# Replacing the rolled steady-state loop of the batch pipeline with one fully unrolled Python loop, shared by all five engine programs

A Trainium2 kernel in raw Bass, reviewed for correctness before it was run.

## The reference

~~~python
import numpy as np
import jax
import jax.numpy as jnp
def _softmax(x, axis=-1):
    return jax.nn.softmax(x, axis=axis)
def _gelu(x):
    return jax.nn.gelu(x, approximate=True)
def _silu(x):
    return jax.nn.silu(x)
def _sigmoid(x):
    return jax.nn.sigmoid(x)
def _layernorm(x, axis=-1, eps=1e-05):
    m = jnp.mean(x, axis=axis, keepdims=True)
    v = jnp.var(x, axis=axis, keepdims=True)
    return (x - m) / jnp.sqrt(v + eps)
def _scatter_add(tgt, idx, src, axis=0):
    return tgt.at[idx].add(src)
def _segment_sum(src, seg, n):
    return jax.ops.segment_sum(src, seg, n)
kernel_name = 'mk_decoder_postln_d1_seqx_r4_1c386c'
def setup_inputs(seed: int=0):
    np.random.seed(seed)
    _w = jnp.asarray
    def _rec_inputs():
        import jax
        import jax.numpy as jnp
        _rk = jax.random.key(seed)
        x = -0.0002928 + 1 * jax.random.normal(jax.random.fold_in(_rk, 1), (16, 256, 256), jnp.float32)
        _lenS = 256 - jax.random.randint(jax.random.fold_in(_rk, 7), (16,), 0, max(1, 256 // 4) + 1, jnp.int32)
        _lenS2 = 256 - jax.random.randint(jax.random.fold_in(_rk, 8), (16,), 0, max(1, 256 // 4) + 1, jnp.int32)
        _ctx_1024P = jax.random.normal(jax.random.fold_in(_rk, 11), (16, 16, 256), jnp.float32)
        _ctx_1024c = jax.random.dirichlet(jax.random.fold_in(_rk, 511), 0.3 * jnp.ones((16,), jnp.float32), (16, 256))
        _ctx_1024t = jnp.einsum('bsk,bkd->bsd', _ctx_1024c, _ctx_1024P)
        _ctx_1024t = _ctx_1024t * jax.lax.rsqrt(jnp.mean(jnp.square(_ctx_1024t)) + 1e-12) * 0.953939
        ctx_1024 = -1.39393e-06 + 0.999914 * (_ctx_1024t + 0.3 * jax.random.normal(jax.random.fold_in(_rk, 611), (16, 256, 256), jnp.float32))
        return (x, ctx_1024)
    x, ctx_1024 = _rec_inputs()
    def _L0_attn_setup():
        import jax, jax.numpy as jnp
        import numpy as np
        D_MODEL = 256
        NHEAD = 16
        MAX_LEN = 512
        B, L = (2, 512)
        key = jax.random.key(seed)
        ks = jax.random.split(key, 6)
        s = 0.02
        inp = {'queries': jax.random.normal(ks[0], (B, L, D_MODEL), dtype=jnp.float32), 'Wq': jax.random.normal(ks[1], (D_MODEL, D_MODEL), dtype=jnp.float32) * s, 'bq': jnp.zeros((D_MODEL,), dtype=jnp.float32), 'Wk': jax.random.normal(ks[2], (D_MODEL, D_MODEL), dtype=jnp.float32) * s, 'bk': jnp.zeros((D_MODEL,), dtype=jnp.float32), 'Wv': jax.random.normal(ks[3], (D_MODEL, D_MODEL), dtype=jnp.float32) * s, 'bv': jnp.zeros((D_MODEL,), dtype=jnp.float32), 'Wo': jax.random.normal(ks[4], (D_MODEL, D_MODEL), dtype=jnp.float32) * s, 'bo': jnp.zeros((D_MODEL,), dtype=jnp.float32)}
        m = jnp.arange(2 * MAX_LEN - 1, dtype=jnp.float32)
        pb_row = -jnp.abs(MAX_LEN - 1 - m) / MAX_LEN
        inp['pos_bias'] = jnp.tile(pb_row[None, :], (NHEAD, 1))
        return inp
    _L0_attn_all = _L0_attn_setup()
    _L0_attn_in = {k: v for k, v in _L0_attn_all.items() if k in ('Wq', 'bq', 'Wk', 'bk', 'Wv', 'bv', 'Wo', 'bo', 'pos_bias')}
    del _L0_attn_all
    def _L0_xattn_setup():
        import jax, jax.numpy as jnp
        import numpy as np
        B, S, H, NH = (2, 512, 256, 4)
        DH = H // NH
        EPS = 1e-06
        def _parallel_stabilized(qh, kh, vh, ig, fg):
            log_fg = jax.nn.log_sigmoid(fg)
            cs = jnp.cumsum(log_fg, axis=2)
            ltr = jnp.tril(jnp.ones((qh.shape[2], qh.shape[2]), dtype=bool))
            log_fg_mat = jnp.where(ltr, cs - jnp.swapaxes(cs, 2, 3), -jnp.inf)
            log_D = log_fg_mat + jnp.swapaxes(ig, 2, 3)
            max_log_D = jnp.max(log_D, axis=-1, keepdims=True)
            D = jnp.exp(log_D - max_log_D)
            qk = jnp.einsum('bhsd,bhtd->bhst', qh, kh) / jnp.sqrt(jnp.float32(DH))
            C = qk * D
            normalizer = jnp.maximum(jnp.abs(jnp.sum(C, axis=-1, keepdims=True)), jnp.exp(-max_log_D))
            return jnp.einsum('bhst,bhtd->bhsd', C / (normalizer + EPS), vh)
        key = jax.random.key(seed)
        ks = jax.random.split(key, 6)
        q = jax.random.normal(ks[0], (B, S, H), dtype=jnp.float32)
        k = jax.random.normal(ks[1], (B, S, H), dtype=jnp.float32)
        v = jax.random.normal(ks[2], (B, S, H), dtype=jnp.float32)
        igate_kernel = jax.random.normal(ks[3], (3 * H, NH), dtype=jnp.float32) * 0.02
        fgate_kernel = jax.random.normal(ks[4], (3 * H, NH), dtype=jnp.float32) * 0.02
        igate_bias = jax.random.normal(ks[5], (NH,), dtype=jnp.float32) * 0.1
        fgate_bias = jnp.linspace(3.0, 6.0, NH, dtype=jnp.float32)
        outnorm_scale = jnp.ones((H,), dtype=jnp.float32)
        return {'q': q, 'k': k, 'v': v, 'igate_kernel': igate_kernel, 'igate_bias': igate_bias, 'fgate_kernel': fgate_kernel, 'fgate_bias': fgate_bias, 'outnorm_scale': outnorm_scale}
    _L0_xattn_all = _L0_xattn_setup()
    _L0_xattn_in = {k: v for k, v in _L0_xattn_all.items() if k in ('igate_kernel', 'igate_bias', 'fgate_kernel', 'fgate_bias', 'outnorm_scale')}
    del _L0_xattn_all
    def _L0_ffn_setup():
        import jax, jax.numpy as jnp
        import numpy as np
        HIDDEN = 256
        INNER = 1024
        def _weight_quant(w):
            scale = 1.0 / jnp.clip(jnp.mean(jnp.abs(w)), 1e-05)
            wq = jnp.clip(jnp.round(w * scale), -1.0, 1.0) / scale
            return w + jax.lax.stop_gradient(wq - w)
        def _act_quant(x):
            scale = 127.0 / jnp.clip(jnp.max(jnp.abs(x), axis=-1, keepdims=True), 1e-05)
            xq = jnp.clip(jnp.round(x * scale), -128.0, 127.0) / scale
            return x + jax.lax.stop_gradient(xq - x)
        def _bitlinear(x, w):
            return jnp.einsum('bsi,oi->bso', _act_quant(x), _weight_quant(w))
        key = jax.random.key(seed)
        k0, k1, k2, k3 = jax.random.split(key, 4)
        x = jax.random.normal(k0, (4, 512, HIDDEN), dtype=jnp.float32)
        w_gate = jax.random.normal(k1, (INNER, HIDDEN), dtype=jnp.float32) / np.sqrt(HIDDEN)
        w_up = jax.random.normal(k2, (INNER, HIDDEN), dtype=jnp.float32) / np.sqrt(HIDDEN)
        w_down = jax.random.normal(k3, (HIDDEN, INNER), dtype=jnp.float32) / np.sqrt(INNER)
        return {'x': x, 'w_gate': w_gate, 'w_up': w_up, 'w_down': w_down}
    _L0_ffn_all = _L0_ffn_setup()
    _L0_ffn_in = {k: v for k, v in _L0_ffn_all.items() if k in ('w_gate', 'w_up', 'w_down')}
    del _L0_ffn_all
    return {'x': x, 'ctx_1024': ctx_1024, 'L0_attn_Wq': _L0_attn_in['Wq'], 'L0_attn_bq': _L0_attn_in['bq'], 'L0_attn_Wk': _L0_attn_in['Wk'], 'L0_attn_bk': _L0_attn_in['bk'], 'L0_attn_Wv': _L0_attn_in['Wv'], 'L0_attn_bv': _L0_attn_in['bv'], 'L0_attn_Wo': _L0_attn_in['Wo'], 'L0_attn_bo': _L0_attn_in['bo'], 'L0_attn_pos_bias': _L0_attn_in['pos_bias'], 'L0_xattn_igate_kernel': _L0_xattn_in['igate_kernel'], 'L0_xattn_igate_bias': _L0_xattn_in['igate_bias'], 'L0_xattn_fgate_kernel': _L0_xattn_in['fgate_kernel'], 'L0_xattn_fgate_bias': _L0_xattn_in['fgate_bias'], 'L0_xattn_outnorm_scale': _L0_xattn_in['outnorm_scale'], 'L0_ffn_w_gate': _L0_ffn_in['w_gate'], 'L0_ffn_w_up': _L0_ffn_in['w_up'], 'L0_ffn_w_down': _L0_ffn_in['w_down']}
def reference(x, ctx_1024, L0_attn_Wq, L0_attn_bq, L0_attn_Wk, L0_attn_bk, L0_attn_Wv, L0_attn_bv, L0_attn_Wo, L0_attn_bo, L0_attn_pos_bias, L0_xattn_igate_kernel, L0_xattn_igate_bias, L0_xattn_fgate_kernel, L0_xattn_fgate_bias, L0_xattn_outnorm_scale, L0_ffn_w_gate, L0_ffn_w_up, L0_ffn_w_down):
    import jax
    import jax.numpy as jnp
    def _L0_attn_ref(queries, Wq, bq, Wk, bk, Wv, bv, Wo, bo, pos_bias):
        import jax, jax.numpy as jnp
        import numpy as np
        D_MODEL = 256
        NHEAD = 16
        MAX_LEN = 512
        B, L = (2, 512)
        Bq, L1, D = queries.shape
        L2 = L1
        H = NHEAD
        Dh = D // H
        q = queries @ Wq.T + bq
        k = queries @ Wk.T + bk
        v = queries @ Wv.T + bv
        q = q.reshape(Bq, L1, H, Dh).transpose(0, 2, 1, 3)
        k = k.reshape(Bq, L2, H, Dh).transpose(0, 2, 1, 3)
        v = v.reshape(Bq, L2, H, Dh).transpose(0, 2, 1, 3)
        idx = jnp.arange(L1)[:, None] - jnp.arange(L2)[None, :] + (L2 - 1)
        attn_mask = pos_bias[:, idx]
        scale = 1.0 / jnp.sqrt(jnp.asarray(Dh, dtype=q.dtype))
        scores = jnp.einsum('bhqd,bhkd->bhqk', q, k) * scale + attn_mask[None]
        attn = jax.nn.softmax(scores, axis=-1)
        heads = jnp.einsum('bhqk,bhkd->bhqd', attn, v)
        out = heads.transpose(0, 2, 1, 3).reshape(Bq, L1, D)
        return out @ Wo.T + bo
    def _L0_xattn_ref(q, k, v, igate_kernel, igate_bias, fgate_kernel, fgate_bias, outnorm_scale):
        import jax, jax.numpy as jnp
        import numpy as np
        B, S, H, NH = (2, 512, 256, 4)
        DH = H // NH
        EPS = 1e-06
        def _parallel_stabilized(qh, kh, vh, ig, fg):
            log_fg = jax.nn.log_sigmoid(fg)
            cs = jnp.cumsum(log_fg, axis=2)
            ltr = jnp.tril(jnp.ones((qh.shape[2], qh.shape[2]), dtype=bool))
            log_fg_mat = jnp.where(ltr, cs - jnp.swapaxes(cs, 2, 3), -jnp.inf)
            log_D = log_fg_mat + jnp.swapaxes(ig, 2, 3)
            max_log_D = jnp.max(log_D, axis=-1, keepdims=True)
            D = jnp.exp(log_D - max_log_D)
            qk = jnp.einsum('bhsd,bhtd->bhst', qh, kh) / jnp.sqrt(jnp.float32(DH))
            C = qk * D
            normalizer = jnp.maximum(jnp.abs(jnp.sum(C, axis=-1, keepdims=True)), jnp.exp(-max_log_D))
            return jnp.einsum('bhst,bhtd->bhsd', C / (normalizer + EPS), vh)
        Bq, Sq, Hq = q.shape
        x = jnp.concatenate([q, k, v], axis=-1)
        ig = x @ igate_kernel + igate_bias
        fg = x @ fgate_kernel + fgate_bias
        ig = jnp.transpose(ig, (0, 2, 1))[..., None]
        fg = jnp.transpose(fg, (0, 2, 1))[..., None]
        qh = jnp.transpose(q.reshape(Bq, Sq, NH, DH), (0, 2, 1, 3))
        kh = jnp.transpose(k.reshape(Bq, Sq, NH, DH), (0, 2, 1, 3))
        vh = jnp.transpose(v.reshape(Bq, Sq, NH, DH), (0, 2, 1, 3))
        h = _parallel_stabilized(qh, kh, vh, ig, fg)
        mean = jnp.mean(h, axis=-1, keepdims=True)
        var = jnp.mean((h - mean) ** 2, axis=-1, keepdims=True)
        h_norm = (h - mean) * jax.lax.rsqrt(var + 1e-05)
        h_norm = h_norm * outnorm_scale.reshape(1, NH, 1, DH)
        out = jnp.transpose(h_norm, (0, 2, 1, 3)).reshape(Bq, Sq, Hq)
        return out
    def _L0_ffn_ref(x, w_gate, w_up, w_down):
        import jax, jax.numpy as jnp
        import numpy as np
        HIDDEN = 256
        INNER = 1024
        def _weight_quant(w):
            scale = 1.0 / jnp.clip(jnp.mean(jnp.abs(w)), 1e-05)
            wq = jnp.clip(jnp.round(w * scale), -1.0, 1.0) / scale
            return w + jax.lax.stop_gradient(wq - w)
        def _act_quant(x):
            scale = 127.0 / jnp.clip(jnp.max(jnp.abs(x), axis=-1, keepdims=True), 1e-05)
            xq = jnp.clip(jnp.round(x * scale), -128.0, 127.0) / scale
            return x + jax.lax.stop_gradient(xq - x)
        def _bitlinear(x, w):
            return jnp.einsum('bsi,oi->bso', _act_quant(x), _weight_quant(w))
        gate = jax.nn.silu(_bitlinear(x, w_gate))
        up = _bitlinear(x, w_up)
        return _bitlinear(gate * up, w_down)
    x = _layernorm(x + _L0_attn_ref(x, L0_attn_Wq, L0_attn_bq, L0_attn_Wk, L0_attn_bk, L0_attn_Wv, L0_attn_bv, L0_attn_Wo, L0_attn_bo, L0_attn_pos_bias), axis=-1)
    x = _layernorm(x + _L0_xattn_ref(x, ctx_1024, ctx_1024, L0_xattn_igate_kernel, L0_xattn_igate_bias, L0_xattn_fgate_kernel, L0_xattn_fgate_bias, L0_xattn_outnorm_scale), axis=-1)
    x = _layernorm(x + _L0_ffn_ref(x, L0_ffn_w_gate, L0_ffn_w_up, L0_ffn_w_down), axis=-1)
    return x
_drawn_inputs = setup_inputs
def setup_inputs(seed=0):
    import zlib
    import numpy as np
    out = dict(_drawn_inputs(seed))
    spreads = {'L0_attn_bq': (0.0, 0.8),
     'L0_attn_bk': (0.0, 0.8),
     'L0_attn_bv': (0.0, 0.1),
     'L0_attn_bo': (0.0, 0.1),
     'L0_xattn_outnorm_scale': (1.0, 0.2)}
    factors = {'L0_attn_Wq': 8.0,
     'L0_attn_Wk': 8.0,
     'L0_attn_Wv': 7.395,
     'L0_attn_pos_bias': 8.0,
     'L0_xattn_igate_bias': 8.0}
    for name, (base, spread) in spreads.items():
        noise = np.random.default_rng([zlib.crc32(name.encode()), seed]).standard_normal(out[name].shape)
        drawn = base * np.exp(spread * noise) if base else spread * noise
        out[name] = jnp.asarray(drawn.astype(out[name].dtype))
    for name, factor in factors.items():
        out[name] = (out[name] * factor).astype(out[name].dtype)
    return out
~~~

## The kernel before

This version passed the check below.

Parts that the change does not touch are left out, as marked.

~~~python
import concourse.bass as bass
import concourse.mybir as mybir
from contextlib import ExitStack
F32 = mybir.dt.float32
BF16 = mybir.dt.bfloat16
ALU = mybir.AluOpType
ACT = mybir.ActivationFunctionType
AX = mybir.AxisListType
B, S, D = 16, 256, 256
NH, DH = 16, 16
XH, XD = 4, 64
FI = 1024
P = 128
TT = S // P
KT = D // P
FT = FI // P
NG, GH = 4, 4
LEAD = 4
NEG_LEAD = 2
RING = 8
MAGIC = 12582912.0
LOW = -3.0e38
Q_PARTS = (0, 1, 0, 1, 2, 0)
K_PARTS = (0, 0, 1, 1, 0, 2)
KS_ROWS = DH * len(Q_PARTS)
class Signal:
    def __init__(self, sem, per_batch):
        self.sem, self.n = sem, per_batch
    def at(self, batch, k):
        return batch * self.n + k
def wait(eng, signal, batch, k):
    value = signal.at(batch, k)
    if isinstance(value, int) and value <= 0:
        return
    eng.wait_ge(signal.sem, value)
def build(nc, x, ctx, Wq, bq, Wk, bk, Wv, bv, Wo, bo, pos_bias, ig_w, ig_b, fg_w, fg_b, norm_w,
          w_gate, w_up, w_down, out):
    es = ExitStack()
    with es:
        def sb(name, shape, dt=F32):
            return es.enter_context(nc.sbuf_tensor(name, shape, dt))
        def sig(name, per_batch=1):
            return Signal(es.enter_context(nc.semaphore(name)), per_batch)
        ident = sb("ident", [P, P])
        ident_b = sb("ident_b", [P, P], BF16)
        causal = sb("causal", [P, P], BF16)
        magic = sb("magic", [P, 1])
        zeros = sb("zeros", [P, 1])
        minus_half = sb("minus_half", [P, 8])
        xhead_sel = sb("xhead_sel", [96, XH, P], BF16)
        bias = sb("bias", [P, TT, NH, S])
        wqT, wkT, wvT, woT = (sb(n, [P, KT, D]) for n in ("wqT", "wkT", "wvT", "woT"))
        bqk = sb("bqk", [P, 2, KT])
        bv_bc, bo_bc, nw_bc = sb("bv_bc", [P, D]), sb("bo_bc", [P, D]), sb("nw_bc", [P, D])
        gate_w = sb("gate_w", [P, 6, 64])
        gate_b = sb("gate_b", [64, 1])
        wg, wu = sb("wg", [P, KT, FI], BF16), sb("wu", [P, KT, FI], BF16)
        wd = sb("wd", [P, FT, D], BF16)
        w_abs = sb("w_abs", [P, 4])
        w_mean = sb("w_mean", [P, 4])
        w_inv = sb("w_inv", [P, 4])
        w_gu = sb("w_gu", [P, 4])
        xin = sb("xin", [P, 2, TT, D])
        xT = sb("xT", [P, KT, S])
        qk_f = sb("qk_f", [P, 2, KT, S])
        parts = sb("parts", [P, 3, 2, KT, S], BF16)
        qs = [sb(f"qs{i}", [KS_ROWS, NH, S], BF16) for i in range(2)]
        ks = [sb(f"ks{i}", [KS_ROWS, NH, S], BF16) for i in range(2)]
        va = [sb(f"va{i}", [P, TT, NH, 32]) for i in range(2)]
        sc = sb("sc", [P, RING, TT, S])
        pr = sb("pr", [P, RING, TT, S])
        mx = sb("mx", [P, RING, TT])
        oT = sb("oT", [P, NG, S])
        xb = sb("xb", [P, TT, D])
        rec = sb("rec", [P, TT, NH])
        y1 = sb("y1", [P, TT, D])
        st = sb("st", [P, 3, TT, 6])
        mv = sb("mv", [P, 3, TT, 2])
        ve = sb("ve", [P, 3, TT])
        rs = sb("rs", [P, 3, TT])
        x1 = sb("x1", [P, 2, TT, D])
        x1T = sb("x1T", [P, KT, S])
        attT = x1T
        cx = sb("cx", [P, TT, D + XD])
        cxT = sb("cxT", [P, KT, S])
        gt = sb("gt", [64, S])
        sp = sb("sp", [64, S])
        cs = sb("cs", [XH, S])
        am = sb("am", [64, S])
        mm = sb("mm", [XH, 2, S])
        md = sb("md", [XH, S], BF16)
        ms = sb("ms", [96, S], BF16)
        aT = sb("aT", [P, TT, XH])
        emT = sb("emT", [P, 2, TT, XH])
        dT = sb("dT", [P, 2, 3 * P])
        cT = sb("cT", [P, 2, 3 * P])
        cv = sb("cv", [P, TT, XH, XD + 1])
        nrm = sb("nrm", [P, 8, TT, XH])
        att = sb("att", [P, TT, D])
        hst = sb("hst", [P, TT, XH, 6])
        hmv = sb("hmv", [P, TT, XH, 2])
        y2 = sb("y2", [P, TT, D])
        x2 = sb("x2", [P, TT, D])
        fs = sb("fs", [P, 8, TT])
        xr = att
        xq = sb("xq", [P, TT, D], BF16)
        xqT = sb("xqT", [P, KT, S], BF16)
        th = sb("th", [P, 2, 512])
        h = sb("h", [P, TT, FI])
        hs = sb("hs", [P, 6, TT])
        hq = sb("hq", [P, TT, FI], BF16)
        hqT = th[:, :, :].rearrange("p a c -> p (a c)").bitcast(BF16).rearrange("p (t j q) -> p t j q", t=TT, j=FT)
        y3 = sb("y3", [P, TT, D])
        nb = sb("nb", [P, 2, TT])
        shift = sb("shift", [P, 2, 2, TT])
        ot = hq[:, :, :].rearrange("p t i -> p (t i)").bitcast(F32)[:, 0:TT * D].rearrange("p (t d) -> p t d", t=TT)
        wst = sc[:, :, :, :].rearrange("p r t k -> p (r t k)")
        ones = cxT[:, 0, 0:P]
        rows = [th[0:1, 0, 0:D], th[0:1, 0, D:2 * D], th[0:1, 1, 0:D], th[0:1, 1, D:2 * D], y1[0:1, 0, :]]
        rows_p = [ot[0:1, i, :] for i in range(2)]
        wst2 = pr[:, :, :, :].rearrange("p r t k -> p (r t k)")
        w_rows = (wst[:, 0:2048], wst[:, 2048:4096], wst2[:, 2048:4096])
        pb = [es.enter_context(nc.psum_tensor(n, [P, 512], F32))
              for n in ("pS0", "pS1", "pT0", "pT1", "pO", "pA", "pB", "pC")]
        pS, pT, pO, shared = pb[0:2], pb[2:4], pb[4], pb[5:8]
        g_set = sig("g_set")
        d_w = sig("d_w")
        d_wf = [sig(f"d_wf{i}") for i in range(3)]
        d_bias = sig("d_bias")
        d_small = sig("d_small")
        a_set = sig("a_set")
        v_set = sig("v_set")
        p_set = sig("p_set")
        x_in = sig("x_in", 16)
        pj_xT = sig("pj_xT")
        xT_sb = sig("xT_sb")
        pj_q, pj_k, pj_v = sig("pj_q"), sig("pj_k"), sig("pj_v")
        q_f, k_f = sig("q_f"), sig("k_f")
        v_sb = sig("v_sb")
        split = sig("split", 8)
        stack = sig("stack", 16 * 12)
        s_ps = sig("s_ps", NH)
        s_mx = sig("s_mx", NH * TT)
        neg_a, neg_g = sig("neg_a", NH), sig("neg_g", NH)
        t_ps, p_sb = sig("t_ps", NH), sig("p_sb", NH)
        o_ps, o_sb = sig("o_ps", NG), sig("o_sb", NG)
        ott, att_v, attT_ps, attT_sb = sig("ott", 2), sig("att_v", 4), sig("attT_ps"), sig("attT_sb")
        xb_in, xb_g = sig("xb_in", 16), sig("xb_g")
        wo_ps, ln1, x1_a = sig("wo_ps"), sig("ln1", 5), sig("x1_a", TT)
        rs_g = [sig(f"rs_g{i}", n) for i, n in enumerate((4, 4, 2))]
        c_in = sig("c_in", 16 * TT)
        cxT_ps, cxT_sb, x1T_ps, x1T_sb = sig("cxT_ps"), sig("cxT_sb"), sig("x1T_ps"), sig("x1T_sb")
        gt_ps, gt_a, gt_v, ms_a = sig("gt_ps"), sig("gt_a", 4), sig("gt_v", 9), sig("ms_a")
        am_ps, am_a = sig("am_ps"), sig("am_a", 2)
        ar_ps, qk_ps, d_sb, c_sb, cv_ps, cv_sb = (sig("ar_ps", XH), sig("qk_ps", XH), sig("d_sb", 2 * XH),
                                                 sig("c_sb", XH), sig("cv_ps", XH), sig("cv_sb", XH))
        gn_v, gn_g, ln2, x2_a = sig("gn_v", 31), sig("gn_g", 4), sig("ln2", 4), sig("x2_a", TT)
        fq_v, xr_a = sig("fq_v", 7), sig("xr_a", TT)
        xq_ps, xq_sb = sig("xq_ps"), sig("xq_sb")
        g_ps, u_ps, th_a, h_v = sig("g_ps", 4), sig("u_ps", 4), sig("th_a", 4), sig("h_v", 8)
        hs_v, hr_a, hq_g = sig("hs_v", 12), sig("hr_a", 2), sig("hq_g", 2)
        hq_ps, hq_sb = sig("hq_ps", 2), sig("hq_sb", 2)
        y_ps, y_v, ln3, out_g = sig("y_ps", 2), sig("y_v", 2), sig("ln3", 4), sig("out_g", 3)
        o_out = sig("o_out", 16)
        passed = {e.engine: sig(f"passed_{n}") for n, e in
                  (("pe", nc.tensor), ("dve", nc.vector), ("pool", nc.gpsimd))}
        uses = [
            ("u2", 3, h_v, 6), ("g3", 3, h_v, 7), ("u3", 3, h_v, 8), ("ar0", 2, d_sb, 2), ("qk0", 2, c_sb, 1),
            ("ar1", 2, d_sb, 4), ("qk1", 2, c_sb, 2), ("ar2", 2, d_sb, 6), ("qk2", 2, c_sb, 3), ("cv0", 2, cv_sb, 1),
            ("cv1", 2, cv_sb, 2), ("cv2", 2, cv_sb, 3), ("ar3", 2, d_sb, 8), ("qk3", 2, c_sb, 4),
            ("ott0", 1, att_v, 3), ("ott1", 1, att_v, 4), ("cv3", 2, cv_sb, 4), ("attT", 1, attT_sb, 1),
            ("wo", 1, ln1, 1), ("hq0", 3, hq_sb, 1), ("cxT", 1, cxT_sb, 1), ("hq1", 3, hq_sb, 2), ("v", -1, v_sb, 1),
            ("y0", 3, y_v, 1), ("x1T", 1, x1T_sb, 1), ("y1", 3, y_v, 2), ("xT", -2, xT_sb, 1), ("gates", 1, gt_a, 1),
            ("q", -2, q_f, 1), ("k", -2, k_f, 1), ("xqT", 2, xq_sb, 1), ("g0", 2, h_v, 1), ("u0", 2, h_v, 2),
            ("g1", 2, h_v, 3), ("u1", 2, h_v, 4), ("g2", 2, h_v, 5), ("am", 1, am_a, 2),
        ]
        names = [u[0] for u in uses]
        def bank_of(name):
            return shared[names.index(name) % len(shared)]
        def live(batch):
            return not isinstance(batch, int) or 0 <= batch < B
        def lease(eng, name, batch):
            n = names.index(name)
            it = batch + uses[n][1]
            for back in range(1, 2 * len(uses)):
                i, m = (it, n - back) if back <= n else (it - 1, n - back + len(uses))
                if m < 0:
                    break
                other, behind, freed, k = uses[m]
                if bank_of(other) is bank_of(name) and live(i - behind):
                    wait(eng, freed, i - behind, k)
                    break
            return bank_of(name)
        block = es.enter_context(nc.Block())
        def apart(eng):
            eng.sem_inc(passed[eng.engine].sem, 1)
        def iterations(eng, body):
            for b in range(-1, 4):
                body(b)
            with eng.Fori(2, B // 2 - 1) as pair:
                body(pair * 2, 0)
                body(pair * 2 + 1, 1)
            for b in range(B - 2, B + 4):
                body(b)
        G_ALL = 21
        V_ROWS = 11
        V_BC = V_ROWS + 5
        V_ABS = V_BC + 3
        V_TERN = V_ABS + 2 + 6
        V_SCALES = V_TERN + 4
        V_ALL = V_SCALES + 6
        tern = [h[:, 0, :].bitcast(BF16), h[:, 1, :].bitcast(BF16), hq[:, :, :].rearrange("p t i -> p (t i)")]
        @block.sync
        def _(sp):
            for i, w in enumerate((Wq, Wk, Wv, Wo)):
                sp.dma_start(wst2[:, i * 512:(i + 1) * 512].rearrange("p (t d) -> p t d", t=KT),
                             w.rearrange("(t p) d -> p t d", p=P)).then_inc(d_w.sem, 16)
            sp.dma_start(xin[:, 0, :, :], x[0].rearrange("(t p) d -> p t d", p=P)).then_inc(x_in.sem, 16)
            for i, r in enumerate((bq, bk, bv, bo, norm_w)):
                sp.dma_start(rows[i], r.rearrange("(a d) -> a d", a=1)).then_inc(d_small.sem, 16)
            sp.wait_ge(g_set.sem, 5)
            for part, (w, b_) in enumerate(((ig_w, ig_b), (fg_w, fg_b))):
                sp.dma_start(gate_w[:, :, 32 * part:32 * part + XH],
                             w.rearrange("(k p) h -> p k h", p=P)).then_inc(d_small.sem, 16)
                sp.dma_start(gate_b[32 * part:32 * part + XH, :],
                             b_.rearrange("(h a) -> h a", a=1)).then_inc(d_small.sem, 16)
            for i, w in enumerate((w_gate, w_up)):
                sp.dma_start(wst[:, i * 2048:(i + 1) * 2048].rearrange("p (t d) -> p t d", t=FT),
                             w.rearrange("(t p) d -> p t d", p=P)).then_inc(d_wf[i].sem, 16)
            sp.dma_start(wst2[:, 2048:4096].rearrange("p (t d) -> p t d", t=KT),
                         w_down.rearrange("(t p) d -> p t d", p=P)).then_inc(d_wf[2].sem, 16)
            for half in range(2):
                for t in range(TT):
                    src = bass.AP(tensor=pos_bias.tensor, offset=half * 8 * 1023 + t * P + S - 1 - (S - 1),
                                  ap=[[1, P], [1023, 8], [1, S]])
                    sp.dma_start(bias[:, t, half * 8:half * 8 + 8, :], src).then_inc(d_bias.sem, 16)
            def load_stack(n, par, which):
                if not live(n):
                    return
                st_, order = ((qs, Q_PARTS), (ks, K_PARTS))[which]
                wait(sp, split, n, 4 * which + 4)
                if which == 0:
                    wait(sp, s_ps, n - 2, NH)
                for g, part in enumerate(order):
                    dst = st_[par][16 * g:16 * g + 16, :, :].rearrange("r (h m) c -> r h (m c)", m=KT)
                    src = parts[:, part, which, :, :].rearrange("p m c -> p (m c)")
                    sp.dma_start(dst, src).then_inc(stack.sem, 16)
            def load_x(n, par):
                if live(n) and not (isinstance(n, int) and n == 0):
                    wait(sp, x_in, n - 1, 16)
                    wait(sp, pj_xT, n - 2, 1)
                    sp.dma_start(xin[:, par, :, :], x[n].rearrange("(t p) d -> p t d", p=P))\
                        .then_inc(x_in.sem, 16)
            def load_ctx(c):
                if live(c):
                    wait(sp, cv_ps, c - 1, XH)
                    for t in range(TT):
                        sp.dma_start(cx[:, t, 0:D], ctx[c][t * P:t * P + P, :])\
                            .then_inc(c_in.sem, 16)
            def load_residual(b):
                if live(b):
                    wait(sp, ln1, b - 1, 1)
                    sp.dma_start(xb[:], x[b].rearrange("(t p) d -> p t d", p=P)).then_inc(xb_in.sem, 16)
            def store(e):
                if live(e):
                    wait(sp, out_g, e, 3)
                    sp.dma_start(out[e].rearrange("(t p) d -> p t d", p=P), ot).then_inc(o_out.sem, 16)
            def body(b, par=None):
                par = b % 2 if par is None else par
                n2, n, c, d = b + 2, b + 1, b - 1, b - 4
                store(d)
                load_ctx(c)
                load_x(n2, par)
                load_stack(n, 1 - par, 0)
                load_stack(n, 1 - par, 1)
                load_residual(b)
            body(-2)
            iterations(sp, body)
            wait(sp, o_out, B, 0)
        @block.gpsimd
        def _(pool):
            def step(ins):
                ins.then_inc(g_set.sem, 1)
            step(pool.memset(ident[:], 0.0))
            step(pool.memset(ident_b[:], 0.0))
            step(pool.memset(causal[:], 0.0))
            step(pool.memset(gate_w[:], 0.0))
            step(pool.memset(gate_b[:], 0.0))
            pool.wait_ge(g_set.sem, 3)
            for t in (ident, ident_b):
                step(pool.affine_select(out=t[:], in_=t[:], compare_op=ALU.not_equal, fill=1.0, base=0,
                                        pattern=[[-1, P]], channel_multiplier=1))
            step(pool.affine_select(out=causal[:], in_=causal[:], compare_op=ALU.is_ge, fill=-1.0e30, base=0,
                                    pattern=[[1, P]], channel_multiplier=-1))
            step(pool.memset(ones, 1.0))
            step(pool.memset(zeros[:], 0.0))
            step(pool.memset(minus_half[:], -0.5))
            step(pool.memset(xhead_sel[:], 0.0))
            step(pool.memset(ms[:], 0.0))
            step(pool.memset(am[:], 0.0))
            for i in range(2):
                step(pool.memset(va[i][:], 1.0))
            step(pool.memset(cx[:], 1.0))
            pool.wait_ge(g_set.sem, 12)
            n = 17
            for off in (0, 32, 64):
                n += 1
                step(pool.affine_select(out=xhead_sel[:], in_=xhead_sel[:], compare_op=ALU.not_equal, fill=-1.0,
                                        base=-off, pattern=[[-1, XH], [0, P]], channel_multiplier=1))
                pool.wait_ge(g_set.sem, n)
            step(pool.memset(magic[:], MAGIC))
            def rstd(batch, which):
                if not live(batch):
                    return
                ready, k = ((ln1, 5), (ln2, 4), (ln3, 4))[which]
                wait(pool, ready, batch, k)
                apart(pool)
                pool.tensor_scalar(ve[:, which, :], mv[:, which, :, 1], 1e-5, None, ALU.add)\
                    .then_inc(rs_g[which].sem, 1)
                if which < 2:
                    pool.tensor_scalar(shift[:, which, 0, :], mv[:, which, :, 0], -1.0, 0.0, ALU.mult, ALU.add)\
                        .then_inc(rs_g[which].sem, 1)
                    wait(pool, (x1_a, x2_a)[which], batch - 1, TT)
                wait(pool, rs_g[which], batch, 1)
                pool.tensor_tensor(rs[:, which, :], ve[:, which, :], minus_half[:, 0:TT], ALU.pow)\
                    .then_inc(rs_g[which].sem, 1)
                if which < 2:
                    wait(pool, rs_g[which], batch, 3)
                    pool.tensor_tensor(shift[:, which, 1, :], shift[:, which, 0, :], rs[:, which, :], ALU.mult)\
                        .then_inc(rs_g[which].sem, 1)
            def split_high(n, which):
                if not live(n):
                    return
                src = qk_f[:, which, :, :]
                wait(pool, (q_f, k_f)[which], n, 1)
                if which == 0:
                    wait(pool, stack, n - 1, 16 * 12)
                apart(pool)
                pool.tensor_scalar(parts[:, 0, which, :, :], src, 1.0, 0.0, ALU.mult, ALU.add).then_inc(split.sem, 1)
                wait(pool, split, n, 4 * which + 1)
                pool.tensor_tensor(src, src, parts[:, 0, which, :, :], ALU.subtract).then_inc(split.sem, 1)
            def split_low(n, which):
                if not live(n):
                    return
                src = qk_f[:, which, :, :]
                wait(pool, split, n, 4 * which + 2)
                apart(pool)
                pool.tensor_scalar(parts[:, 1, which, :, :], src, 1.0, 0.0, ALU.mult, ALU.add).then_inc(split.sem, 1)
                wait(pool, split, n, 4 * which + 3)
                pool.tensor_tensor(parts[:, 2, which, :, :], src, parts[:, 1, which, :, :], ALU.subtract)\
                    .then_inc(split.sem, 1)
            def negated(b, s):
                if not live(b):
                    return
                lin = b * NH + s
                pool.wait_ge(s_mx.sem, TT * (lin + 1))
                apart(pool)
                pool.tensor_scalar(sc[:, s % RING, 1, :], sc[:, s % RING, 1, :], -1.0, mx[:, s % RING, 1:2],
                                   ALU.mult, ALU.add).then_inc(neg_g.sem, 1)
            def inner_quantised(f, t):
                if not live(f):
                    return
                wait(pool, hr_a, f, t + 1)
                wait(pool, hq_ps, f - 1, t + 1)
                wait(pool, o_out, f - 1, 16)
                apart(pool)
                for j in range(2):
                    ins = pool.tensor_scalar(hq[:, t, j * 512:j * 512 + 512], h[:, t, j * 512:j * 512 + 512], 1.0,
                                             -MAGIC, ALU.mult, ALU.add)
                ins.then_inc(hq_g.sem, 1)
            def output(e):
                if not live(e):
                    return
                wait(pool, rs_g[2], e, 2)
                apart(pool)
                pool.tensor_scalar(nb[:, 0, :], mv[:, 2, :, 0], -1.0, 0.0, ALU.mult, ALU.add).then_inc(out_g.sem, 1)
                wait(pool, out_g, e, 1)
                pool.tensor_tensor(nb[:, 1, :], nb[:, 0, :], rs[:, 2, :], ALU.mult).then_inc(out_g.sem, 1)
                wait(pool, out_g, e, 2)
                wait(pool, o_out, e - 1, 16)
                apart(pool)
                for t in range(TT):
                    ins = pool.tensor_scalar(ot[:, t, :], y3[:, t, :], rs[:, 2, t:t + 1], nb[:, 1, t:t + 1],
                                             ALU.mult, ALU.add)
                ins.then_inc(out_g.sem, 1)
            def head_rstd(f):
                if not live(f):
                    return
                wait(pool, gn_v, f, 22)
                apart(pool)
                pool.tensor_scalar(nrm[:, 6, :, :], nrm[:, 5, :, :], 1e-5, None, ALU.add).then_inc(gn_g.sem, 1)
                wait(pool, gn_g, f, 1)
                pool.tensor_tensor(nrm[:, 7, :, :], nrm[:, 6, :, :],
                                   minus_half[:, 0:TT * XH].rearrange("p (t h) -> p t h", t=TT), ALU.pow)\
                    .then_inc(gn_g.sem, 1)
            def mem_scaled(f):
                if not live(f):
                    return
                wait(pool, gn_v, f, 31)
                pool.tensor_tensor(y2[:], y2[:], nw_bc[:, :].unsqueeze(1).to_broadcast([P, TT, D]), ALU.mult)\
                    .then_inc(gn_g.sem, 1)
            def mem_residual(f, par):
                if not live(f):
# ... lines 404 to 406 left out
            def residual_in(b):
# ... lines 408 to 412 left out
                pool.tensor_tensor(xb[:], xb[:],
                                   bo_bc[:, :].unsqueeze(1).to_broadcast([P, TT, D]), ALU.add)\
                    .then_inc(xb_g.sem, 1)
            def body(b, par=None):
                par = b % 2 if par is None else par
                n2, n, c, f, e = b + 2, b + 1, b - 1, b - 2, b - 3
# ... lines 419 to 447 left out
                negated(n, 7)
            body(-2)
            iterations(pool, body)
        @block.tensor
        def _(pe):
# ... lines 453 to 502 left out
            def values(b, g, par):
                if not live(b):
                    return
                G = b * NG + g
# ... lines 507 to 681 left out
            def rows_turned(f):
# ... lines 683 to 686 left out
                transposes(bank, xq[:, :, :], ident_b[:], xq_ps)
            def body(b, par=None):
                par = b % 2 if par is None else par
                n2, n, c, f, e = b + 2, b + 1, b - 1, b - 2, b - 3
# ... lines 691 to 763 left out
            pe.wait_ge(v_set.sem, V_BC)
            body(-2)
            pe.wait_ge(v_set.sem, V_ABS)
            pe.matmul(pb[3][:, 0:3], ones, w_abs[:, 0:3], start=True, stop=True).then_inc(p_set.sem, 1)
# ... lines 768 to 780 left out
            pe.wait_ge(v_set.sem, V_ALL)
            iterations(pe, body)
        @block.scalar
        def _(act):
# ... lines 785 to 793 left out
            def exponentials(b, s):
# ... lines 795 to 797 left out
                if s % GH == 0:
                    G = b * NG + s // GH - 1
# ... lines 800 to 945 left out
            def inner_copy(f, t):
# ... lines 947 to 950 left out
                act.activation(flat(hqT[:, t, :, :]), bank_of(f"hq{t}")[:, :].bitcast(BF16), ACT.Copy)\
                    .then_inc(hq_sb.sem, 1)
            def body(b, par=None):
                par = b % 2 if par is None else par
                n2, c, f, e = b + 2, b - 1, b - 2, b - 3
# ... lines 956 to 1022 left out
            act.wait_ge(g_set.sem, G_ALL)
            body(-2)
            act.wait_ge(v_set.sem, V_ABS + 2)
            for i in range(3):
                act.activation(w_rows[i], w_rows[i], ACT.Identity, bias=magic[:, :], scale=w_inv[:, i:i + 1])\
                    .then_inc(a_set.sem, 1)
            iterations(act, body)
        @block.vector
        def _(dve):
# ... lines 1032 to 1315 left out
            def attention_residual(c):
# ... lines 1317 to 1321 left out
                dve.tensor_tensor(y1[:, :, :].rearrange("p t d -> p (t d)"), bank_of("wo")[:, :],
                                  xb[:, :, :].rearrange("p t d -> p (t d)"), ALU.add).then_inc(ln1.sem, 1)
            def body(b, par=None):
                par = b % 2 if par is None else par
                n, c, f, e = b + 1, b - 1, b - 2, b - 3
# ... lines 1327 to 1407 left out
            dve.wait_ge(d_bias.sem, 16 * 4)
            iterations(dve, body)
_INS = ["x", "ctx_1024", "L0_attn_Wq", "L0_attn_bq", "L0_attn_Wk", "L0_attn_bk", "L0_attn_Wv", "L0_attn_bv",
        "L0_attn_Wo", "L0_attn_bo", "L0_attn_pos_bias", "L0_xattn_igate_kernel", "L0_xattn_igate_bias",
        "L0_xattn_fgate_kernel", "L0_xattn_fgate_bias", "L0_xattn_outnorm_scale", "L0_ffn_w_gate",
        "L0_ffn_w_up", "L0_ffn_w_down"]
def kernel(**inputs):
    import numpy as _np
    import concourse.bacc as _bacc
    from concourse import mybir as _mybir
    from concourse.bass_utils import run_bass_kernel_spmd as _run
    nc = _bacc.Bacc("TRN2", target_bir_lowering=False, num_devices=1)
    arrays, args = {}, []
    for name in _INS:
        a = _np.ascontiguousarray(inputs[name])
        arrays[f"in_{name}"] = a
        args.append(nc.dram_tensor(f"in_{name}", a.shape, _mybir.dt.from_np(a.dtype), kind="ExternalInput").ap())
    args.append(nc.dram_tensor("out", (B, S, D), _mybir.dt.float32, kind="ExternalOutput").ap())
# ... lines 1426 to 1429 left out
~~~

## The change

Every engine runs the same software pipeline over the 16 batches through the helper `iterations`. The earlier form unrolled the fill and drain trips and ran the middle trips in pairs inside a hardware `Fori`, with the trip register feeding addresses and semaphore values. The new form emits every trip from one Python `range`, so all batch indices, buffer parities and wait values become build-time constants, and the loop branch and register arithmetic disappear. The `live` guards trim the stages that fall outside the batch range at both ends.

~~~diff
--- before.py
+++ after.py
@@ -194,14 +194,9 @@
         block = es.enter_context(nc.Block())
         def apart(eng):
             eng.sem_inc(passed[eng.engine].sem, 1)
         def iterations(eng, body):
-            for b in range(-1, 4):
-                body(b)
-            with eng.Fori(2, B // 2 - 1) as pair:
-                body(pair * 2, 0)
-                body(pair * 2 + 1, 1)
-            for b in range(B - 2, B + 4):
+            for b in range(-1, B + 3):
                 body(b)
         G_ALL = 21
         V_ROWS = 11
         V_BC = V_ROWS + 5
~~~

## The check

The check is the build for the chip, then a run in the instruction-level simulator with its race detector on. The run must end, and the outputs must be finite and agree with the reference within bounds. The ways it can end:

A. it passes
B. a data race: two accesses to the same memory (SBUF, PSUM or DRAM) that nothing orders, a PSUM bank conflict among them
C. a semaphore race: a wait that different increments can meet, or an increment or clear that is not ordered with a wait and can change what the wait sees
D. deadlock or hang: instructions wait on each other for ever, whether the build finds the cycle, the simulator stops, or the run times out
E. NaN or inf turns up in an output or on the way
F. wrong values: finite, but they differ from the reference by more than the check allows
G. a read of memory that was never written or still holds another tile's data, or an access out of bounds
H. the build refuses the kernel: no space, an operand or instruction that the hardware rules do not allow, or a check of the builder such as low-precision accumulation
I. the chip stops the program with an error

## The review, before the run

**Trip range (highest risk).** The old code ran `range(-1, 4)`, giving b = -1..3. It then ran pairs 2..6 of `eng.Fori(2, B // 2 - 1)`, giving b = 4..13, and finally `range(B - 2, B + 4)`, giving b = 14..19. That is 21 trips ending at b = 19. The new `range(-1, B + 3)` ends at b = 18, which is 20 trips.

So the question is which stage has live work at b = 19.

- Pool, PE, ACT: the deepest lag named in their bodies is `e = b - 3`. At b = 18 this is e = 15, the last batch. At b = 19 it is 16, and `live` rejects it, so these engines lose nothing.
- DVE: its body names the same `e = b - 3`, so it loses nothing either.
- SP: its body is different: `n2, n, c, d = b + 2, b + 1, b - 1, b - 4`, followed by `store(d)`. At b = 18, d = 14. Batch 15 needs b = 19, which is no longer emitted.

**Counts on `o_out`.** Each `store` performs one `dma_start(out[e]...)` with `.then_inc(o_out.sem, 16)`. Stores now run for batches 0..14, so the total is 15 × 16 = 240.

After the loop SP executes `wait(sp, o_out, B, 0)`. With `o_out = sig("o_out", 16)`, `at(16, 0)` is 16·16 + 0 = 256. That value is positive, so the early return in `wait` does not apply and `wait_ge(256)` is emitted. Nothing else shown increments `o_out`, so the semaphore stops at 240 and SP waits for ever. `out[15]` is also never written, but the stuck wait comes before any comparison of outputs.

**Could anything stop sooner?**
- The other `o_out` waits still close. `output(15)` waits for `o_out` at (14, 16), which is 240. `inner_quantised(15, t)` waits for the same 240. `store(14)` is the first action of SP's trip 18 and needs only `out_g` of batch 14, which Pool's `output(14)` raises. No earlier engine is stuck.
- Pool's `output(15)` still fills `ot` at b = 18; only its consumer is missing.
- Loads: `load_x(b + 2)`, `load_stack(b + 1)`, `load_ctx(b - 1)` and `load_residual(b)` all finish batch 15 by b = 16.

**Parity.** The rolled form passed 0 for `pair * 2` and 1 for `pair * 2 + 1`. The unrolled form uses `b % 2`, which gives the same values. Safe.

**`live` and `lease` with integers.** For symbolic batches `live` was always true. For b = 4..13, the offsets used by the stages, and the `i - behind` values in `lease` (behind from -2 to 3, i equal to the trip or one less), stay within 0..15. The chosen bank and the wait are therefore unchanged. Safe.

**`wait` with integers.** In the middle trips the values are positive and equal what the register expressions gave. The old drain trips already used immediates as large as those of batch 15, for example `stack` at 192 per batch. Safe.

**Special case in `load_x`.** `isinstance(n, int) and n == 0` skips only batch 0, which is loaded in setup. The unrolled middle trips have n ≥ 6. Safe.

**Races, PSUM banks, NaN, numerics.** The instruction order of each engine and its semaphore edges are unchanged apart from SP's missing store of batch 15 and the branch and register work. SBUF and PSUM allocations, dtypes and arithmetic are untouched. The program text grows, but the dynamic work does not.

**Least trusted place.** The upper bound `B + 3` in `iterations`, set against SP's `d = b - 4` and its final `wait(sp, o_out, B, 0)`. The bound suits the compute engines' deepest stage, but SP runs one stage behind them.

Chances: A 2%, B 1%, C 1%, D 93%, E 0.5%, F 1%, G 0.5%, H 1%, I 0%.

Forecast: D.

## The result

The version deadlocked.

~~~text
DeadlockException: Deadlock detected!
simulate(): machine quiescent with 5 timeline(s) still parked — deadlock:
  core 0 I-16296: parked on SemWait { wait: SyncWait { sync_type: semaphore, id: 179, ant_name: Some("o_out"), wait_mode: sem_ge_imm, wait_value: Some(256), wait_reg: None }, receive_overhead_ns: 0 }
  core 0 I-16302: parked on SemWait { wait: SyncWait { sync_type: semaphore, id: 97, ant_name: Some("barrier_Pool_Activation_PE_DVE_SP_release"), wait_mode: sem_ge_imm, wait_value: Some(1), wait_reg: None }, receive_overhead_ns: 4 }
  core 0 I-16304: parked on SemWait { wait: SyncWait { sync_type: semaphore, id: 97, ant_name: Some("barrier_Pool_Activation_PE_DVE_SP_release"), wait_mode: sem_ge_imm, wait_value: Some(1), wait_reg: None }, receive_overhead_ns: 12 }
  core 0 I-16306: parked on SemWait { wait: SyncWait { sync_type: semaphore, id: 97, ant_name: Some("barrier_Pool_Activation_PE_DVE_SP_release"), wait_mode: sem_ge_imm, wait_value: Some(1), wait_reg: None }, receive_overhead_ns: 11 }
  core 0 I-16310: parked on SemWait { wait: SyncWait { sync_type: semaphore, id: 96, ant_name: Some("barrier_Pool_Activation_PE_DVE_SP_gather"), wait_mode: sem_ge_imm, wait_value: Some(4), wait_reg: None }, receive_overhead_ns: 8 }
  Core 0: SP is stuck at I-16296 (UnconditionalBranch, just after kernel.py:262): o_out (Sem179) is 240 and must be >= 256. Everything found on this core that adds to it has run; SP I-463 (DMACopy, kernel.py:262) is the last in program order.
  Core 0: DVE is stuck at I-16306 (EventSemaphore, just after kernel.py:1115): barrier_Pool_Activation_PE_DVE_SP_release (Sem97) is 0 and must be >= 1. PL I-16311 (EventSemaphore) would add 4, but comes 1 instruction after I-16310, where PL is stuck.
  Core 0: PE is stuck at I-16304 (EventSemaphore, just after kernel.py:622): barrier_Pool_Activation_PE_DVE_SP_release (Sem97) is 0 and must be >= 1. PL I-16311 (EventSemaphore) would add 4, but comes 1 instruction after I-16310, where PL is stuck.
  Core 0: ACT is stuck at I-16302 (EventSemaphore, just after kernel.py:946): barrier_Pool_Activation_PE_DVE_SP_release (Sem97) is 0 and must be >= 1. PL I-16311 (EventSemaphore) would add 4, but comes 1 instruction after I-16310, where PL is stuck.
  Core 0: PL is stuck at I-16310 (EventSemaphore, just after kernel.py:378): barrier_Pool_Activation_PE_DVE_SP_gather (Sem96) is 3 and must be >= 4. SP I-16307 (Drain, just after kernel.py:262) would add 1, but comes 1 instruction after I-16296, where SP is stuck.
~~~

## The repair

A later version passed the same check. Against the failing version:

~~~diff
--- before.py
+++ after.py
@@ -189,19 +189,19 @@
                 other, behind, freed, k = uses[m]
                 if bank_of(other) is bank_of(name) and live(i - behind):
                     wait(eng, freed, i - behind, k)
                     break
             return bank_of(name)
         block = es.enter_context(nc.Block())
         def apart(eng):
             eng.sem_inc(passed[eng.engine].sem, 1)
         def iterations(eng, body):
-            for b in range(-1, B + 3):
+            for b in range(-1, B + 4):
                 body(b)
         G_ALL = 21
         V_ROWS = 11
         V_BC = V_ROWS + 5
         V_ABS = V_BC + 3
         V_TERN = V_ABS + 2 + 6
         V_SCALES = V_TERN + 4
         V_ALL = V_SCALES + 6
         tern = [h[:, 0, :].bitcast(BF16), h[:, 1, :].bitcast(BF16), hq[:, :, :].rearrange("p t i -> p (t i)")]
~~~

## Why

The fault is the upper bound in `for b in range(-1, B + 3):`. The last trip it emits is b = 18.

The earlier form ended with `for b in range(B - 2, B + 4):`, so its last trip was b = 19. Its rolled middle, `eng.Fori(2, B // 2 - 1)`, covered b = 4 to 13. The earlier form ran 21 trips from b = -1; the new range gives 20.

The missing trip matters to SP. Its body sets `n2, n, c, d = b + 2, b + 1, b - 1, b - 4` and begins with `store(d)`. Trips 4 to 18 store d = 0 to 14, which is 15 stores. Batch 15 needs b = 19.

Each store ends in `.then_inc(o_out.sem, 16)`, so `o_out` reaches 15 × 16 = 240. After `iterations(sp, body)`, SP runs `wait(sp, o_out, B, 0)`. With `o_out = sig("o_out", 16)` that is `at(16, 0)` = 256, which is positive, so `wait` emits it.

In code order, the waiter is this last statement of SP's program, and every store stands before it. By then all the stores have run, and nothing later adds to `o_out`. No cycle is needed: the wait asks for an increment that was never emitted. The tool says so: "o_out (Sem179) is 240 and must be >= 256. Everything found on this core that adds to it has run".

The other four parked engines are a consequence. Each engine's closing barrier follows its own program.
- Pool stands at the gather, "is 3 and must be >= 4". The missing 1 would come from SP's Drain, which follows SP's stuck wait.
- DVE, PE and ACT stand at the release, which Pool would raise one instruction after its gather.

So DVE, PE and ACT wait for Pool, Pool waits for SP, and SP waits for a store that does not exist.

The repair changes one token, `B + 3` to `B + 4`. The last trip becomes b = 19, d = 15 is live, `out[15]` is stored, and `o_out` reaches 256. This is a cure: the missing transfer is put back, and the final wait is left as strict as before. Lowering the wait to 240 would have removed the message but left `out[15]` unwritten (not run).

The helper is shared, so the other engines get trip 19 too. On Pool, `output(e)` then has e = 16, which `live` rejects. The earlier form also ended every engine at b = 19.

The unrolling itself is not at fault. The passing repair keeps the `Fori` removed, the parity from `b % 2` and the integer waits.

The failing run stopped before any comparison of outputs, so it says nothing of the values of batches 0 to 14. The passing repair covers all of them.

## On a chip

It would hang on a chip as well, because the code makes SP wait for 256 on a semaphore that only 15 stores of 16 ever raise. The Trainium skill's page "Debugging Trainium Hangs" lists an unsatisfiable set of semaphore waits among the causes of kernel hangs, and says that an execute which outlives its timeout returns `NRT_TIMEOUT` or status 1204. No chip run is shown.

## The review in hindsight

The review named the cause and the right letter. The deciding step was to ask which stage has live work at the one dropped trip, and to ask it of each engine's own lags. The compute bodies gave `e = b - 3`, done at b = 18, while SP gave "At b = 18, d = 14. Batch 15 needs b = 19, which is no longer emitted."

It then turned the missing store into numbers, 15 × 16 = 240 against `at(16, 0)` = 256, and the tool printed both. It also checked that the other waits on `o_out`, in `output(15)` and `inner_quantised(15, t)`, need only 240, so nothing would stop sooner. The run agrees: Pool, PE, ACT and DVE all reached the closing barrier.

One small limit: it judged Pool, PE, ACT and DVE by the lags their bodies name, since much of those bodies is left out. The barrier state shows that these engines finished the trips they were given; by itself it does not show that they needed no further trip.

## What to carry to other kernels

When a pipeline loop shared by several engines is rewritten, write down the first and last trip of the old and new forms, and find the engine with the deepest lag. The drain must run until that lag's last batch: here B - 1 + 4 = 19, set by the storing engine and not by the compute engines. Then multiply out the increments of each completion semaphore and compare them with the final wait. When the tool says that everything which adds to a semaphore has run, look for an increment that was never emitted before looking for a cycle.
